# A change to a kernel

A Trainium2 kernel in raw Bass. Each change is traced through the code before it is run; then its result is given, and at the end why.

## The inputs

From the reference program:

~~~python
kernel_name = 'mk_adaln_d1_jaxref_r8_967b26'
~~~

The reference program's inputs, by name, type and shape:

~~~text
L0_attn_x: float32 [1, 2048, 128]
L0_attn_w_qkv: float32 [384, 128]
L0_attn_w_gated: float32 [128, 128]
L0_attn_w_proj: float32 [128, 128]
L0_attn_gn_weight: float32 [128]
L0_attn_gn_bias: float32 [128]
L0_ffn_weight_q: int8 [128, 128]
L0_ffn_weight_scale: float32 [128]
L0_ffn_bias: float32 [128]
L0_c: float32 [1, 128]
L0_wmod: float32 [128, 768]
~~~

## The kernel

This version passes the check below. Parts that the changes do not touch are left out, as marked.

~~~python
from contextlib import ExitStack
import numpy as np
import concourse.bass as bass
from concourse import mybir
F32 = mybir.dt.float32
BF16 = mybir.dt.bfloat16
I32 = mybir.dt.int32
ALU = mybir.AluOpType
ACT = mybir.ActivationFunctionType
AX = mybir.AxisListType
P = 128
T = 2048
C = 128
H, D = 16, 8
L = 32
NJ = P // L
NG = H // NJ
TILES = T // P
GT = 2
GROUPS = TILES // GT
GW = GT * P
NC = GW // L
EARLY = 4
BLOCKS = GT * NJ + 1
LN_EPS = 1e-5
Q_EPS = 1e-6
Q_MAX = 127.0
ROUND = 12582912.0
WIDTHS = dict(ident=P, rope=GT * 4 * C, carry=P, mask=L, kmask=L, jmask=NJ, until=NJ, heads=P)
# ... lines 30 to 33 left out
CONSTS = _n
def constants():
# ... lines 36 to 42 left out
    def frame(fn, sign):
        return fn(t[:, None] * freq[None, :])[:, None, :] * growth[None] ** (sign * t[:, None, None])
    def table(first, second):
        return np.stack([first, second], axis=2).reshape(GT, P, C)
    cq, sq, ck, sk = frame(np.cos, 1.0), frame(np.sin, 1.0), frame(np.cos, -1.0), frame(np.sin, -1.0)
    scale = D ** -0.5
    rope = np.concatenate([scale * table(cq, cq), table(ck, ck), scale * table(-sq, sq), table(-sk, sk)], axis=2)
    carry = np.zeros((H, 2, D // 2, H, 2, D // 2))
    for h in range(H):
# ... lines 52 to 57 left out
    c = {
        "ident": np.eye(P),
        "rope": rope.transpose(1, 0, 2).reshape(P, GT * 4 * C),
        "carry": carry.reshape(P, P),
        "mask": np.arange(L)[None, :] >= (p % L)[:, None],
# ... lines 63 to 68 left out
def build(nc, x, wqkvg, wproj, gn, wq8, frow, wmod, consts, out):
    with ExitStack() as ctx:
        def sb(name, shape, dt=F32):
            return ctx.enter_context(nc.sbuf_tensor(name, shape, dt))
        def sem(name):
            return ctx.enter_context(nc.semaphore(name))
        X = sb("X", [P, TILES, C])
        K = sb("K", [P, CONSTS])
# ... lines 77 to 102 left out
        wpart = sb("wpart", [C, 3, C], BF16)
        st1 = sb("st1", [P, TILES, 9])
        mv1 = sb("mv1", [P, TILES, 2])
        rs1 = sb("rs1", [P, TILES])
        XN = sb("XN", [P, 2, GT, C])
        HTR = sb("HTR", [C, GT, NJ, NJ, L])
        HT = sb("HT", [C, GROUPS, GW])
        SG = sb("SG", [C, T])
        T1 = sb("T1", [P, 2, 2 * C])
        T2 = sb("T2", [P, 2, 2 * C])
        QK = sb("QK", [P, 2, GT, 2 * C])
        QG = sb("QG", [C, 2, NG, GW])
        KX = sb("KX", [C, 2, NC, NJ, L])
        VX = sb("VX", [P, 3, NJ, GT * NG, NJ, D])
        VB = sb("VB", [P, 2, NJ, GT, C])
        AM = sb("AM", [P, 3, NJ * P])
        SC = sb("SC", [C, 2, BLOCKS, L])
        PV = sb("PV", [C, 2, BLOCKS, L])
        Y = sb("Y", [C, T])
        SGY = sb("SGY", [C, T])
# ... lines 123 to 129 left out
        WA = sb("WA", [C, C])
        WB = sb("WB", [C, C])
# ... lines 132 to 134 left out
        XB = sb("XB", [P, GROUPS, GT, C])
        st2 = sb("st2", [P, TILES, 9])
        mv2 = sb("mv2", [P, TILES, 2])
        rs2 = sb("rs2", [P, TILES])
        nb2 = sb("nb2", [P, TILES])
        Z = sb("Z", [P, 2, GT, C])
        ZC = sb("ZC", [P, 2, GT, C])
        H2 = sb("H2", [P, 3, GT, C])
        am = sb("am", [P, TILES])
        xs = sb("xs", [P, TILES])
        rx = sb("rx", [P, TILES])
        U = sb("U", [P, 2, GT, C])
        rbias = sb("rbias", [P, 2])
        XQ = sb("XQ", [C, 2, GW], BF16)
        OUT = sb("OUT", [P, GROUPS, GT, C])
        def bank(name):
            return ctx.enter_context(nc.psum_tensor(name, [P, 512], F32))
# ... lines 152 to 166 left out
        rope_loaded = [sem("rope_loaded0"), sem("rope_loaded1")]
        ht_tile, ht_first, v_first, qg_first = sem("ht_tile"), sem("ht_first"), sem("v_first"), sem("qg_first")
        st1_ready, vb_zeroed, qg1_zeroed = sem("st1_ready"), sem("vb_zeroed"), sem("qg1_zeroed")
        consts_loaded = sem("consts_loaded")
# ... lines 171 to 182 left out
        xn_ready, ht_psum, ht_ready = sem("xn_ready"), sem("ht_psum"), sem("ht_ready")
        qkv_psum, v_psum = sem("qkv_psum"), sem("v_psum")
        g_psum, g_ready = sem("g_psum"), sem("g_ready")
        rope_parts, qk_ready, vb_ready = sem("rope_parts"), sem("qk_ready"), sem("vb_ready")
        kt_psum, kx_ready = sem("kt_psum"), sem("kx_ready")
        qg_ready = sem("qg_ready")
        v_stored = [sem("v_stored0"), sem("v_stored1")]
        htr_ready, vx_first, vx_psum = sem("htr_ready"), sem("vx_first"), sem("vx_psum")
        vx_loaded = [sem(f"vx_loaded{b}") for b in range(3)]
        warm_zeroed = sem("warm_zeroed")
        states_zeroed = sem("states_zeroed")
        kv_psum, states_ready = sem("kv_psum"), sem("states_ready")
        prefix_ready, pv_zeroed = sem("prefix_ready"), sem("pv_zeroed")
        a_psum, a_ready, y_partial = sem("a_psum"), sem("a_ready"), sem("y_partial")
        y_psum, y_ready, gn_stats = sem("y_psum"), sem("y_ready"), sem("gn_stats")
        gn_step, gn_psum, gn_ve, gn_rstd = sem("gn_step"), sem("gn_psum"), sem("gn_ve"), sem("gn_rstd")
        gate_ready, prep_step = sem("gate_ready"), sem("prep_step")
# ... lines 200 to 211 left out
        values = nc.dram_tensor("values", (GROUPS, L, NJ * GW), F32, kind="Internal").ap()
# ... lines 213 to 216 left out
        def _(sp):
            def load_x(g, n):
                t = slice(GT * g, GT * (g + n))
                sp.dma_start(X[:, t, :], x_tiles[:, t, :]).then_inc(x_loaded[g], 16)
# ... lines 221 to 232 left out
            sp.dma_start(Frow[:].rearrange("p a c -> p (a c)"), frow.partition_broadcast(P)).then_inc(out_weights_loaded, 16)
            def store_v(g):
                b = g % 2
                sp.wait_ge(vb_ready, GT * g)
                sp.dma_start(values[g].rearrange("s (m x) -> m s x", m=NJ), VB[:, b, NJ - 1].rearrange("p i c -> p (i c)"))\
                    .then_inc(v_stored[b], 16)
            def load_v(g):
# ... lines 240 to 248 left out
                for j in range(NJ):
                    sp.dma_start(VX[L * j:L * j + L, b, :, :, j, :].rearrange("p m n e -> p (m n) e"), parts[j])\
                        .then_inc(vx_loaded[b], 16)
            store_v(1)
            for g in range(1, GROUPS):
                load_v(g)
# ... lines 255 to 264 left out
        def _(pool):
# ... lines 266 to 271 left out
            def ln1_root(g):
                t = slice(GT * g, GT * g + GT)
                pool.wait_ge(ln1_mv, GT * (g + 1))
                pool.tensor_tensor(rs1[:, t], mv1[:, t, 1], expo[:], ALU.pow).then_inc(ln1_rstd, 1)
            def center(g):
                pool.wait_ge(ln1_rstd, g + 1)
                if g == 2:
                    pool.wait_ge(ht_tile, GT)
                else:
                    pool.wait_ge(ht_psum, g - 2)
                for i in range(GT):
                    n = GT * g + i
                    pool.tensor_scalar(XN[:, g % 2, i, :], X[:, n, :], mv1[:, n, 0:1], rs1[:, n:n + 1],
                                       ALU.subtract, ALU.mult).then_inc(xn_ready, 1)
            def repeat_first(i):
                pool.wait_ge(ht_first, i + 1)
                tokens = HT[:, 0, P * i:P * i + P].rearrange("p (m t) -> p m t", m=NJ)
                pool.tensor_copy(HTR[:, i], tokens[:, :, None, :].to_broadcast([C, NJ, NJ, L])).then_inc(htr_ready, 1)
            def ln2_root(g):
                t = slice(GT * g, GT * g + GT)
                pool.wait_ge(ln2_mv, GT * (g + 1))
                pool.tensor_tensor(rs2[:, t], mv2[:, t, 1], expo[:], ALU.pow).then_inc(ln2_rstd, 1)
            def add_rotations(g, i):
                n = GT * g + i
                pool.wait_ge(rope_parts, 2 * (n + 1))
                if g >= 2:
                    pool.wait_ge(kv_psum, g - 1)
                pool.tensor_tensor(QK[:, g % 2, i, :], T1[:, n % 2, :], T2[:, n % 2, :], ALU.add).then_inc(qk_ready, 1)
            def gate_y(g):
                pool.wait_ge(y_ready, g + 1)
                pool.wait_ge(g_ready, g + 1)
                t = slice(GW * g, GW * g + GW)
                pool.tensor_tensor(SGY[:, t], Y[:, t], SG[:, t], ALU.mult).then_inc(gated_y, 1)
            def gated_weights():
                pool.wait_ge(gate_ready, 2)
                pool.tensor_tensor(gscale[:], Frow[:, 0, :], gate[:, 1, :], ALU.mult).then_inc(prep_step, 1)
                pool.tensor_tensor(WpG[:], Wp[:], gate[:, 0, :], ALU.mult).then_inc(prep_step, 1)
                pool.tensor_tensor(gbias[:], Frow[:, 1, :], gate[:, 1, :], ALU.mult).then_inc(gates_ready, 1)
                pool.wait_ge(prep_step, 1)
                pool.tensor_tensor(wf[:], wf0[:], gscale[:], ALU.mult).then_inc(prep_step, 1)
            def normed_weights():
                pool.wait_ge(prep_step, 2)
                pool.tensor_scalar(WpW[:], WpG[:], Gn[:, 0:1], None, ALU.mult).then_inc(gates_ready, 1)
                pool.tensor_scalar(WpB[:], WpG[:], Gn[:, 1:2], None, ALU.mult).then_inc(gates_ready, 1)
            def split_weights(k):
                part, rest, after = [(0, wf, wf1), (1, wf1, wf2), (2, wf2, None)][k]
                pool.wait_ge(prep_step, 3 + 2 * k)
                ins = pool.tensor_copy(wpart[:, part, :], rest[:])
                if after is None:
                    ins.then_inc(gates_ready, 1)
                else:
                    ins.then_inc(prep_step, 1)
                    pool.wait_ge(prep_step, 4 + 2 * k)
                    pool.tensor_tensor(after[:], rest[:], wpart[:, part, :], ALU.subtract).then_inc(prep_step, 1)
            pool.memset(QG[:, 0], 0.0).then_inc(qg_zeroed, 1)
            pool.memset(st2[:, :, 6:8], 0.0)
            pool.memset(st2[:, :, 8:9], C * LN_EPS)
            pool.memset(gst[:, 6 * GROUPS:6 * GROUPS + 2], 0.0)
            pool.memset(gst[:, 6 * GROUPS + 2:6 * GROUPS + 3], T * LN_EPS).then_inc(eps_ready, 1)
            ln1_root(0)
            ln1_root(1)
            repeat_first(0)
            add_rotations(0, 0)
            repeat_first(1)
            ln1_root(2)
            center(2)
            add_rotations(1, 0)
            add_rotations(1, 1)
            ln1_root(3)
            for g in range(GROUPS):
                if g + 3 < GROUPS:
                    center(g + 3)
                if g + 2 < GROUPS:
                    add_rotations(g + 2, 0)
                    add_rotations(g + 2, 1)
                if 1 <= g <= EARLY:
                    gate_y(g - 1)
                if g + 4 < GROUPS:
                    ln1_root(g + 4)
                if g == 3:
                    gated_weights()
                if g == 4:
                    normed_weights()
                if g in (5, 6, 7):
                    split_weights(g - 5)
            pool.wait_ge(gn_ve, 1)
            pool.tensor_tensor(grs[:], gve[:], expo[:, 0:1], ALU.pow).then_inc(gn_rstd, 1)
            def add_bias(g):
                pool.wait_ge(x2_ready, g + 1)
                pool.tensor_tensor(XB[:, g], X2[:, g], gbias[:, None, :].to_broadcast([P, GT, C]),
                                   ALU.add).then_inc(xb_ready, 1)
            def add_shift(g):
                pool.wait_ge(zc_ready, g + 1)
                if g >= 3:
                    pool.wait_ge(u_ready, GT * (g - 2))
                pool.tensor_tensor(H2[:, g % 3], ZC[:, g % 2], mrow[:, 1:2, :].to_broadcast([P, GT, C]), ALU.add)\
                    .then_inc(h2_ready, 1)
            pool.wait_ge(wb_ready, 1)
            for g in range(EARLY + 2, GROUPS):
                gate_y(g)
            ln2_root(0)
            ln2_root(1)
            ln2_root(2)
            for g in range(2, GROUPS - 1):
                add_shift(g - 2)
                add_bias(g - 2)
                ln2_root(g + 1)
            add_shift(GROUPS - 3)
            add_shift(GROUPS - 2)
            add_bias(GROUPS - 3)
            add_shift(GROUPS - 1)
            add_bias(GROUPS - 2)
            add_bias(GROUPS - 1)
        @block.scalar
        def _(act):
            act.dma_start(CWmod[:, 0:1 + 2 * C], wmod[:, 0:1 + 2 * C]).then_inc(mod_loaded, 16)
# ... lines 388 to 391 left out
            def norm_first(i):
                act.wait_ge(mcol_ready, 2)
                act.wait_ge(ht_tile, i + 1)
                act.activation(HT[:, 0, P * i:P * i + P], pF0[i][:, 0:P], ACT.Identity, bias=mcol[:, 0:1], scale=mcol[:, 1:2])\
                    .then_inc(ht_first, 1)
            def prefix_first():
                act.wait_ge(v_psum, GT)
                act.wait_ge(vb_zeroed, 1)
                for k in (NJ - 1, 0, 1, 2):
                    rows = slice(0, L * (k + 1))
                    act.copy(VB[rows, 0, k].rearrange("p i c -> p (i c)"), pA[1][rows, 0:GW]).then_inc(v_first, 1)
            def keep_rows():
                act.wait_ge(mod_psum, 2)
                act.copy(mrow[:], pA[0][:].rearrange("p (a c) -> p a c", a=4)).then_inc(mrow_ready, 1)
            def spread_v(i):
                act.wait_ge(vx_zeroed, 1)
                act.wait_ge(vx_psum, i + 1)
                for j in range(NJ):
                    rows = slice(L * j, L * j + L)
                    act.copy(VX[rows, 0, :, NG * i:NG * i + NG, j, :],
                             pV0[i][rows, :].rearrange("p (m n k e) -> p m n k e", m=NJ, n=NG, k=NJ)[:, :, :, j, :])\
                        .then_inc(vx_first, 1)
            def norm_in(g):
                act.wait_ge(ht_psum, g)
                act.activation(HT[:, g, :], pH[:, 0:GW], ACT.Identity, bias=mcol[:, 0:1], scale=mcol[:, 1:2])\
                    .then_inc(ht_ready, 1)
            def gate_in(g):
                act.wait_ge(g_psum, g + 1)
                act.activation(SG[:, GW * g:GW * g + GW], pH[:, GW:2 * GW], ACT.Silu).then_inc(g_ready, 1)
            def late_gates_in(k):
                act.wait_ge(g_psum, EARLY + 2 * (k + 1))
                t = GW * (EARLY + 2 * k)
                act.activation(SG[:, t:t + 2 * GW], pQ[k][:], ACT.Silu).then_inc(g_ready, 2)
            def spread_k(g):
                act.wait_ge(consts_loaded, 16)
                act.wait_ge(kt_psum, g + 1)
                if g >= 2:
                    act.wait_ge(a_psum, GT * (g - 1))
                for j in range(NJ):
                    act.activation(KX[:, g % 2, :, j, :], pK[:, GW:2 * GW].rearrange("p (n t) -> p n t", t=L), ACT.Copy,
                                   scale=const["jmask"][:, j:j + 1])\
                        .then_inc(kx_ready, 1)
            def spread_q(g):
                b = g % 2
                act.wait_ge(kt_psum, g + 1)
                if g == 1:
                    act.wait_ge(qg1_zeroed, 1)
                if g >= 2:
                    act.wait_ge(y_psum, g - 1)
                for q in range(NG):
                    rows = slice(L * q, L * q + L)
                    act.copy(QG[rows, b, q, :], pK[rows, 0:GW]).then_inc(qg_ready, 1)
            def keep_y(g):
                act.wait_ge(y_psum, g + 1)
                if g == GROUPS - 1:
                    act.wait_ge(gn_stats, GROUPS)
                act.copy(Y[:, GW * g:GW * g + GW], pY[:, 0:GW]).then_inc(y_ready, 1)
            def store_v(g):
                b = g % 2
                act.wait_ge(vb_ready, GT * g)
                act.dma_start(values[g].rearrange("s (m x) -> m s x", m=NJ), VB[:, b, NJ - 1].rearrange("p i c -> p (i c)"))\
                    .then_inc(v_stored[b], 16)
            norm_first(0)
            norm_first(1)
            norm_in(1)
            prefix_first()
            spread_k(0)
            keep_rows()
            spread_v(0)
            spread_v(1)
            for g in range(GROUPS):
                if g >= 1:
                    keep_y(g - 1)
                    if g + 1 < GROUPS:
                        store_v(g + 1)
                if g == 0:
                    norm_in(2)
                if g + 1 < GROUPS:
                    spread_q(g + 1)
                    spread_k(g + 1)
                if g + 3 < GROUPS:
                    norm_in(g + 3)
                if g < EARLY:
                    gate_in(g)
            keep_y(GROUPS - 1)
            def keep_x2(g):
                act.wait_ge(ln2_stats, GT * (g + 1))
                act.copy(X2[:, g], pP[g % 4][:, 0:GW].rearrange("p (i c) -> p i c", i=GT)).then_inc(x2_ready, 1)
            def normed_x(g):
                act.wait_ge(x2_ready, g + 1)
                act.wait_ge(nb2_ready, g + 1)
                if g >= 2:
                    act.wait_ge(zc_ready, g - 1)
                for i in range(GT):
                    n = GT * g + i
                    act.activation(Z[:, g % 2, i, :], X2[:, g, i, :], ACT.Identity, bias=nb2[:, n:n + 1],
                                   scale=rs2[:, n:n + 1]).then_inc(z_ready, 1)
            def quantize(g):
                b = g % 2
                act.wait_ge(rx_ready, g + 1)
                if g >= 2:
                    act.wait_ge(u_psum, g - 1)
                for i in range(GT):
                    n = GT * g + i
                    act.activation(U[:, b, i, :], H2[:, g % 3, i, :], ACT.Identity, bias=rbias[:, 0:1],
                                   scale=rx[:, n:n + 1]).then_inc(u_ready, 1)
            def unbias_tile(i):
                act.wait_ge(u_psum, GROUPS - 1 + i + 1)
                act.activation(XQ[:, (GROUPS - 1) % 2, P * i:P * i + P], pT[i][:, 0:P], ACT.Identity,
                               bias=rbias[:, 1:2]).then_inc(xq_ready, 1)
            def unbias(g):
                b = g % 2
                act.wait_ge(u_psum, g + 1)
                if g >= 2:
                    act.wait_ge(ffn_psum, g - 1)
                act.activation(XQ[:, b, :], pU[b][:, 0:GW], ACT.Identity, bias=rbias[:, 1:2]).then_inc(xq_ready, 1)
# ... lines 508 to 533 left out
        def _(dve):
            def ln1(g):
                dve.wait_ge(x_loaded[g], 16)
                dve.wait_ge(st1_ready, 1)
                for i in range(GT):
                    n = GT * g + i
                    dve.bn_stats(st1[:, n, 0:6], X[:, n, :]).then_inc(ln1_stats, 1)
                for i in range(GT):
                    n = GT * g + i
                    dve.wait_ge(ln1_stats, n + 1)
                    dve.bn_aggr(mv1[:, n, :], st1[:, n, :]).then_inc(ln1_mv, 1)
            def ln1_apply(g):
                dve.wait_ge(ln1_rstd, g + 1)
                for i in range(GT):
                    n = GT * g + i
                    dve.tensor_scalar(XN[:, g % 2, i, :], X[:, n, :], mv1[:, n, 0:1], rs1[:, n:n + 1],
                                      ALU.subtract, ALU.mult).then_inc(xn_first, 1)
            def rope(g, i):
                dve.wait_ge(rope_loaded[i], 16)
                n = GT * g + i
                ps = pQ[n % 2]
                dve.wait_ge(qkv_psum, n + 1)
                if n >= 2:
                    dve.wait_ge(qk_ready, n - 1)
                dve.tensor_tensor(T1[:, n % 2, :], ps[:, 0:2 * C], const["rope"][:, 4 * C * i:4 * C * i + 2 * C], ALU.mult).then_inc(rope_parts, 1)
                by_half = lambda u: u.rearrange("p (h r i) -> p h r i", r=2, i=D // 2)
                dve.tensor_tensor(by_half(T2[:, n % 2, :]), by_half(ps[:, 0:2 * C])[:, :, ::-1, :],
                                  by_half(const["rope"][:, 4 * C * i + 2 * C:4 * C * i + 4 * C]), ALU.mult).then_inc(rope_parts, 1)
            def prefix_v(g, i):
                b, n = g % 2, GT * g + i
                dve.wait_ge(consts_loaded, 16)
                if i == 0 and g >= 2:
                    dve.wait_ge(kv_psum, g - 1)
                    if g >= 3:
                        dve.wait_ge(v_stored[b], 16 * ((g - 1) // 2))
                dve.tensor_tensor(VB[:, b, :, i, :], pQ[n % 2][:, None, 2 * C:3 * C].to_broadcast([P, NJ, C]),
                                  const["until"][:, :, None].to_broadcast([P, NJ, C]), ALU.mult).then_inc(vb_ready, 1)
            def prefixes(g):
                dve.wait_ge(kv_psum, g + 1)
                if g >= 2:
                    dve.wait_ge(states_ready, GT * (g - 1))
                dve.tensor_tensor(PV[:, g % 2, 1:BLOCKS, :], pR[:, 0:GW].rearrange("p (k e) -> p k e", e=L),
                                  const["kmask"][:, None, :].to_broadcast([C, GT * NJ, L]), ALU.mult).then_inc(prefix_ready, 1)
            def states(g, i):
                b = g % 2
                if i == 0:
                    dve.wait_ge(prefix_ready, g + 1)
                    if g < 2:
                        dve.wait_ge(pv_zeroed, 1)
                    if g >= 2:
                        dve.wait_ge(y_psum, g - 1)
                    dve.tensor_tensor(SC[:, b, 0:NJ + 1, :], pR[:, None, GW:GW + L].to_broadcast([C, NJ + 1, L]),
                                      PV[:, b, 0:NJ + 1, :], ALU.add).then_inc(states_ready, 1)
                else:
                    dve.wait_ge(states_ready, GT * g + 1)
                    dve.tensor_tensor(SC[:, b, NJ + 1:BLOCKS, :], SC[:, b, NJ:NJ + 1, :].to_broadcast([C, NJ, L]),
                                      PV[:, b, NJ + 1:BLOCKS, :], ALU.add).then_inc(states_ready, 1)
            def mask_scores(n):
                dve.wait_ge(a_psum, n + 1)
                if n >= 3:
                    dve.wait_ge(y_partial, n - 2)
                dve.tensor_tensor(AM[:, n % 3, :].rearrange("p (m t) -> p m t", t=L),
                                  pA[n % 2][:].rearrange("p (m t) -> p m t", t=L),
                                  const["mask"][:, None, :].to_broadcast([P, NJ * NG, L]), ALU.mult)\
                    .then_inc(a_ready, 1)
            def group_stats(g):
                dve.wait_ge(y_ready, g + 1)
                dve.bn_stats(gst[:, 6 * g:6 * g + 6], Y[:, GW * g:GW * g + GW]).then_inc(gn_stats, 1)
            def gates(k):
                raw = mrow[:, ::3, :]
                if k == 0:
                    dve.wait_ge(mrow_ready, 1)
                    dve.scalar_tensor_tensor(gate_abs[:], raw, -1.0, raw, ALU.mult, ALU.max).then_inc(mod_step, 1)
                    dve.tensor_scalar(gate_sgn[:], raw, 0.0, 2.0, ALU.is_ge, ALU.mult).then_inc(mod_step, 1)
                elif k == 1:
                    dve.tensor_scalar(cb1[:], mrow[:, 2, :], 1.0, None, ALU.add)
                    dve.wait_ge(mod_step, 2)
                    dve.tensor_scalar(gate_big[:], gate_abs[:], 0.25, None, ALU.max).then_inc(mod_step, 1)
                else:
                    dve.wait_ge(mod_step, 3)
                    dve.scalar_tensor_tensor(gate[:], gate_sgn[:], -1.0, gate_big[:], ALU.add, ALU.mult)\
                        .then_inc(gate_ready, 1)
                    dve.wait_ge(out_weights_loaded, 16 * 4)
                    dve.tensor_copy(wf0[:], W8[:]).then_inc(gate_ready, 1)
            dve.memset(warm[:], 0.0).then_inc(warm_zeroed, 1)
            dve.memset(SC[:, 1, BLOCKS - 1, :], 0.0).then_inc(states_zeroed, 1)
            dve.memset(PV[:, :, 0, :], 0.0).then_inc(pv_zeroed, 1)
            dve.memset(QG[:, 1], 0.0).then_inc(qg1_zeroed, 1)
            dve.memset(VB[:, 0, 0:NJ - 1], 0.0).then_inc(vb_zeroed, 1)
            ln1(0)
            ln1(1)
            dve.wait_ge(mod_psum, 1)
            dve.tensor_copy(mcol[:, 0:1], pA[0][:, 0:1]).then_inc(mcol_ready, 1)
            dve.tensor_scalar(mcol[:, 1:2], pA[0][:, 1:2], 1.0, None, ALU.add).then_inc(mcol_ready, 1)
            ln1_apply(0)
            ln1_apply(1)
            dve.memset(VX[:, 2], 0.0).then_inc(vx2_zeroed, 1)
            def add_second():
                dve.wait_ge(rope_parts, 2 * GT)
                dve.wait_ge(qk_ready, 1)
                dve.tensor_tensor(QK[:, 0, 1, :], T1[:, 1, :], T2[:, 1, :], ALU.add).then_inc(qk_ready, 1)
            def spread_first():
                dve.wait_ge(kt_psum, 1)
                dve.wait_ge(qg_zeroed, 1)
                for q in range(NG):
                    rows = slice(L * q, L * q + L)
                    dve.tensor_copy(QG[rows, 0, q, :], pH[rows, GW:2 * GW]).then_inc(qg_first, 1)
            rope(0, 0)
            rope(0, 1)
            add_second()
            ln1(2)
            spread_first()
            rope(1, 0)
            rope(1, 1)
            prefix_v(1, 0)
            prefix_v(1, 1)
            for g in range(GROUPS):
                prefixes(g)
                states(g, 0)
                states(g, 1)
                mask_scores(GT * g)
                if g >= 1 and g + 2 < GROUPS:
                    rope(g + 2, 0)
                mask_scores(GT * g + 1)
                if g == 0:
                    ln1(3)
                    rope(2, 0)
                if g + 2 < GROUPS:
                    prefix_v(g + 2, 0)
                    rope(g + 2, 1)
                    prefix_v(g + 2, 1)
                if g >= 1:
                    group_stats(g - 1)
                if g + 4 < GROUPS:
                    ln1(g + 4)
                if g < 3:
                    gates(g)
            dve.wait_ge(y_psum, GROUPS)
            dve.bn_stats(gst[:, 6 * (GROUPS - 1):6 * GROUPS], pY[:, 0:GW]).then_inc(gn_stats, 1)
            dve.wait_ge(eps_ready, 1)
            dve.wait_ge(gn_stats, GROUPS)
            dve.bn_aggr(gmv[:, 0:2], gst[:]).then_inc(gn_step, 1)
            dve.wait_ge(gn_step, 1)
            dve.tensor_scalar(gmv[:, 2:3], gmv[:, 0:1], -1.0, None, ALU.mult).then_inc(gn_step, 1)
            dve.scalar_tensor_tensor(gmv[:, 1:2], gmv[:, 0:1], gmv[:, 0:1], gmv[:, 1:2], ALU.mult, ALU.add)\
                .then_inc(gn_step, 1)
            dve.wait_ge(gn_psum, 1)
            dve.tensor_copy(ghead[:], pR[:, 0:3]).then_inc(gn_step, 1)
            dve.tensor_tensor(nmw[:], pR[:, 2:3], Gn[:, 0:1], ALU.mult).then_inc(gn_step, 1)
            dve.wait_ge(gn_step, 4)
            dve.scalar_tensor_tensor(gve[:], ghead[:, 0:1], ghead[:, 2:3], ghead[:, 1:2], ALU.mult, ALU.add)\
                .then_inc(gn_ve, 1)
            dve.wait_ge(gn_step, 5)
            dve.wait_ge(gates_ready, 3)
            dve.tensor_scalar(WpN[:], WpG[:], nmw[:], None, ALU.mult).then_inc(gn_step, 1)
            dve.wait_ge(gn_step, 6)
            dve.wait_ge(gn_rstd, 1)
            dve.scalar_tensor_tensor(WB[:], WpN[:], grs[:], WpB[:], ALU.mult, ALU.add).then_inc(wb_ready, 1)
            def gate_y(g):
                dve.wait_ge(y_ready, g + 1)
                dve.wait_ge(g_ready, EARLY + 2)
                t = slice(GW * g, GW * g + GW)
                dve.tensor_tensor(SGY[:, t], Y[:, t], SG[:, t], ALU.mult).then_inc(gated_late, 1)
            for g in range(EARLY, EARLY + 2):
                gate_y(g)
            def shift(g):
                t = slice(GT * g, GT * g + GT)
                dve.wait_ge(ln2_rstd, g + 1)
                dve.scalar_tensor_tensor(nb2[:, t], mv2[:, t, 0], -1.0, rs2[:, t], ALU.mult, ALU.mult)\
                    .then_inc(nb2_ready, 1)
            def ln2(g):
                dve.wait_ge(proj_psum, g + 1)
                for i in range(GT):
                    dve.bn_stats(st2[:, GT * g + i, 0:6], pP[g % 4][:, P * i:P * i + P]).then_inc(ln2_stats, 1)
                for i in range(GT):
                    n = GT * g + i
                    dve.wait_ge(ln2_stats, n + 1)
                    dve.bn_aggr(mv2[:, n, :], st2[:, n, :]).then_inc(ln2_mv, 1)
            def modulate(g):
                dve.wait_ge(z_ready, GT * (g + 1))
                if g >= 2:
                    dve.wait_ge(h2_ready, g - 1)
                dve.tensor_tensor(ZC[:, g % 2], Z[:, g % 2], cb1[:, None, :].to_broadcast([P, GT, C]), ALU.mult)\
                    .then_inc(zc_ready, 1)
            def finish(g, i):
                b, n = g % 2, GT * g + i
                dve.wait_ge(ffn_psum, g + 1)
                dve.wait_ge(xb_ready, g + 1)
                dve.scalar_tensor_tensor(OUT[:, g, i, :], pF[b][:, P * i:P * i + P], xs[:, n:n + 1],
                                         XB[:, g, i, :], ALU.mult, ALU.add).then_inc(out_ready, 1)
            def absmax(g):
                t = slice(GT * g, GT * g + GT)
                dve.wait_ge(h2_ready, g + 1)
                dve.tensor_reduce(am[:, t], H2[:, g % 3], AX.X, ALU.max, apply_absolute_value=True)\
                    .then_inc(amax_ready, 1)
            def scale(g):
                t = slice(GT * g, GT * g + GT)
                dve.wait_ge(amax_ready, g + 1)
                dve.tensor_scalar(xs[:, t], am[:, t], Q_EPS, 1.0 / Q_MAX, ALU.max, ALU.mult).then_inc(xs_ready, 1)
            def inverse(g):
                t = slice(GT * g, GT * g + GT)
                dve.wait_ge(xs_ready, g + 1)
                dve.reciprocal(rx[:, t], xs[:, t]).then_inc(rx_ready, 1)
# ... lines 737 to 779 left out
        def _(pe):
            ident = const["ident"]
            def keep_warm(n, at=pA[0]):
                for _ in range(n):
                    pe.matmul(at[:, 0:P], warm[:], warm[:], start=True, stop=True)
            pe.wait_ge(warm_zeroed, 1)
            keep_warm(9)
            pe.wait_ge(mod_loaded, 16)
            pe.wait_ge(silu_ready, 1)
            pe.matmul(pA[0][:, 0:1], Wmod[:, 0:C], silu_c[:], start=True, stop=True)
            pe.matmul(pA[0][:, 1:2], Wmod[:, C:2 * C], silu_c[:], start=True, stop=True).then_inc(mod_psum, 1)
            def transpose_x(g):
                pe.wait_ge(ident_loaded, 16)
                if g == 1:
                    pe.wait_ge(xn_first, GT * 2)
                    pe.wait_ge(ht_first, 1)
                else:
                    pe.wait_ge(xn_ready, GT * (g - 1))
                    pe.wait_ge(ht_ready, g - 1)
                if g >= 4:
                    pe.wait_ge(g_ready, min(g - 3, EARLY))
                for i in range(GT):
                    ins = pe.transpose(pH[:, P * i:P * i + P], XN[:, g % 2, i, :], ident)
                ins.then_inc(ht_psum, 1)
            def project_qkv(g, i):
                n = GT * g + i
                pe.wait_ge(ht_ready, g)
                if g == 1:
                    pe.wait_ge(rope_parts, 2 * (n - 1))
                else:
                    pe.wait_ge(vb_ready, n - 1 - GT)
                tokens = HT[:, g, P * i:P * i + P]
                pe.matmul(pQ[n % 2][:, 0:3 * C], tokens, Wqkv[:], start=True, stop=True).then_inc(qkv_psum, 1)
            def project_gate(g):
                pe.wait_ge(ht_ready, min(g + 2, GROUPS - 1))
                if g >= 1:
                    pe.wait_ge(g_ready, g)
                pe.matmul(pH[:, GW:2 * GW], Wg[:], HT[:, g, :], start=True, stop=True).then_inc(g_psum, 1)
            def late_gate(g):
                k, half = (g - EARLY) // 2, (g - EARLY) % 2
                pe.wait_ge(vb_ready, TILES - GT)
                pe.matmul(pQ[k][:, GW * half:GW * half + GW], Wg[:], HT[:, g, :], start=True, stop=True)\
                    .then_inc(g_psum, 1)
            def transpose_qk(g):
                b = g % 2
                pe.wait_ge(kx_ready, NJ * g)
                if g >= 2:
                    pe.wait_ge(qg_ready, NG * (g - 1))
                for i in range(GT):
                    pe.wait_ge(qk_ready, GT * g + i + 1)
                    ins = pe.transpose(pK[:, P * i:P * i + P], QK[:, b, i, 0:C], ident)
                for i in range(GT):
                    ins = pe.transpose(pK[:, GW + P * i:GW + P * i + P], QK[:, b, i, C:2 * C], ident)
                ins.then_inc(kt_psum, 1)
            def add_prefixes(g):
                b = g % 2
                if g == 0:
                    pe.wait_ge(v_first, NJ)
                else:
                    pe.wait_ge(vb_ready, GT * g)
                    pe.wait_ge(states_ready, GT * g)
                for i in range(GT):
                    for q in range(NG):
                        ch = slice(L * q, L * q + L)
                        pe.matmul(pR[ch, P * i:P * i + P], QK[:, b, i, C + L * q:C + L * q + L], VB[:, b, :, i, ch],
                                  start=True, stop=True, skip_group_check=True)
            def carry_state(g):
                if g == 0:
                    pe.wait_ge(states_zeroed, 1)
                pe.matmul(pR[:, GW:GW + L], const["carry"], SC[:, (g - 1) % 2, BLOCKS - 1, :],
                          start=True, stop=True, skip_group_check=True).then_inc(kv_psum, 1)
            def scores(g, i):
                b, n = g % 2, GT * g + i
                if n == 0:
                    pe.wait_ge(mrow_ready, 1)
                elif n == 1:
                    pe.wait_ge(v_first, NJ)
                else:
                    pe.wait_ge(a_ready, n - 1)
                for m in range(NJ):
                    t = slice(P * i + L * m, P * i + L * m + L)
                    ins = pe.matmul(pA[n % 2][:, P * m:P * m + P],
                                    KX[:, b, NJ * i + m, :, :].rearrange("p j s -> p (j s)"), QG[:, b, :, t],
                                    start=True, stop=True)
                ins.then_inc(a_psum, 1)
            def times_v(g, i):
                n = GT * g + i
                pe.wait_ge(a_ready, n + 1)
                for m in range(NJ):
                    k = NJ * i + m
                    for q in range(NG):
                        ins = pe.matmul(pY[L * q:L * q + L, L * k:L * k + L],
                                        VX[:, g % 3, m, NG * i + q].rearrange("p j e -> p (j e)"),
                                        AM[:, n % 3, P * m + L * q:P * m + L * q + L],
                                        start=(k == 0), stop=False, skip_group_check=True)
                ins.then_inc(y_partial, 1)
            def times_states(g, i):
                b = g % 2
                pe.wait_ge(states_ready, GT * g + i + 1)
                for m in range(NJ):
                    k = NJ * i + m
                    for q in range(NG):
                        ins = pe.matmul(pY[L * q:L * q + L, L * k:L * k + L], SC[:, b, NJ * i + m, :],
                                        QG[:, b, q, L * k:L * k + L], start=False, stop=True, skip_group_check=True)
                if i == GT - 1:
                    ins.then_inc(y_psum, 1)
            def transpose_first(i):
                pe.wait_ge(ident_loaded, 16)
                pe.wait_ge(xn_first, i + 1)
                pe.transpose(pF0[i][:, 0:P], XN[:, 0, i, :], ident).then_inc(ht_tile, 1)
            def project_first(i):
                pe.wait_ge(weights_loaded, 16)
                pe.wait_ge(ht_first, i + 1)
                tokens = HT[:, 0, P * i:P * i + P]
                pe.matmul(pQ[i][:, 0:2 * C], tokens, Wqkv[:, 0:2 * C], start=True, stop=True).then_inc(qkv_psum, 1)
                pe.matmul(pA[1][:, P * i:P * i + P], tokens, Wqkv[:, 2 * C:3 * C], start=True, stop=True).then_inc(v_psum, 1)
            def transpose_qk_first(i):
                pe.wait_ge(qk_ready, i + 1)
                pe.wait_ge(ht_ready, 1)
                pe.transpose(pH[:, GW + P * i:GW + P * i + P], QK[:, 0, i, 0:C], ident)
                ins = pe.transpose(pK[:, GW + P * i:GW + P * i + P], QK[:, 0, i, C:2 * C], ident)
                if i == GT - 1:
                    ins.then_inc(kt_psum, 1)
            def values_first(i):
                pe.wait_ge(htr_ready, i + 1)
                if i == 1:
                    pe.wait_ge(qg_first, NG)
                for m in range(NJ):
                    ins = pe.matmul(pV0[i][:, P * m:P * m + P], HTR[:, i, m].rearrange("p j t -> p (j t)"), Wqkv[:, 2 * C:3 * C],
                                    start=True, stop=True)
                ins.then_inc(vx_psum, 1)
            keep_warm(2, pR)
            transpose_first(0)
            transpose_first(1)
            keep_warm(1, pR)
            project_first(0)
            project_first(1)
            transpose_x(1)
            pe.wait_ge(mod_rows_loaded, 16)
            pe.matmul(pA[0][:], silu_c[:].to_broadcast([C, P]), Wmod[:, 2 * C:6 * C], start=True, stop=True).then_inc(mod_psum, 1)
            transpose_qk_first(0)
            transpose_qk_first(1)
            values_first(0)
            project_qkv(1, 0)
            project_qkv(1, 1)
            pe.wait_ge(consts_loaded, 16)
            add_prefixes(0)
            carry_state(0)
            for g in range(GROUPS):
                b = g % 2
                if g == 0:
                    pe.wait_ge(qg_first, NG)
                else:
                    pe.wait_ge(qg_ready, NG * g)
                pe.wait_ge(kx_ready, NJ * (g + 1))
                scores(g, 0)
                if g == 0:
                    values_first(1)
                    scores(g, 1)
                    transpose_qk(g + 1)
                    pe.wait_ge(vx_first, GT * NJ)
                    transpose_x(2)
                else:
                    if g + 1 < GROUPS:
                        transpose_qk(g + 1)
                    if g + 2 < GROUPS:
                        project_qkv(g + 2, 0)
                    scores(g, 1)
                if g >= 1:
                    pe.wait_ge(y_ready, g)
                if g >= 1:
                    pe.wait_ge(vx_loaded[g % 3], 16 * NJ * ((g + 2) // 3))
                times_v(g, 0)
                times_states(g, 0)
                if g == 0:
                    project_qkv(g + 2, 0)
                if g + 2 < GROUPS:
                    project_qkv(g + 2, 1)
                if g < EARLY:
                    project_gate(g)
                if g + 3 < GROUPS and g >= 1:
                    transpose_x(g + 3)
                times_v(g, 1)
                times_states(g, 1)
                if g == 0:
                    transpose_x(3)
                if g + 1 < GROUPS:
                    add_prefixes(g + 1)
                    carry_state(g + 1)
            def residual(g):
                b = g % 4
                if g == 2:
                    pe.wait_ge(y_ready, GROUPS)
                if g == 3:
                    pe.wait_ge(ht_ready, GROUPS - 1)
                if g >= 4:
                    pe.wait_ge(x2_ready, g - 3)
                pe.matmul(pP[b][:, 0:GW], ident, X[:, GT * g:GT * g + GT, :].rearrange("p i c -> p (i c)"),
                          start=True, stop=False, skip_group_check=True)
            def project_out(g):
                b = g % 4
                if g < EARLY:
                    pe.wait_ge(gated_y, g + 1)
                elif g < EARLY + 2:
                    pe.wait_ge(gated_late, g - EARLY + 1)
                else:
                    pe.wait_ge(gated_y, g - 1)
                for i in range(GT):
                    t = slice(GW * g + P * i, GW * g + P * i + P)
                    dst = pP[b][:, P * i:P * i + P]
                    pe.matmul(dst, SG[:, t], WB[:], start=False, stop=False, skip_group_check=True)
                    ins = pe.matmul(dst, SGY[:, t], WA[:], start=False, stop=True, skip_group_check=True)
                ins.then_inc(proj_psum, 1)
            def transpose_u(g):
                b = g % 2
                pe.wait_ge(u_ready, GT * (g + 1))
                if g >= 2:
                    pe.wait_ge(xq_ready, g - 1)
                for i in range(GT):
                    ins = pe.transpose(pU[b][:, P * i:P * i + P], U[:, b, i, :], ident)
                ins.then_inc(u_psum, 1)
            def feed_forward(g):
                b = g % 2
                pe.wait_ge(xq_ready, g + 1)
                if g >= 2:
                    pe.wait_ge(out_ready, GT * (g - 1))
                for i in range(GT):
                    for w in range(3):
                        ins = pe.matmul(pF[b][:, P * i:P * i + P], XQ[:, b, P * i:P * i + P], wpart[:, w, :],
                                        start=(w == 0), stop=(w == 2))
                ins.then_inc(ffn_psum, 1)
            late_gate(EARLY)
            late_gate(EARLY + 1)
            residual(3)
            pe.wait_ge(gn_step, 3)
            pe.matmul(pR[:, 0:3], const["heads"], gmv[:], start=True, stop=True).then_inc(gn_psum, 1)
            late_gate(EARLY + 2)
            late_gate(EARLY + 3)
            residual(0)
            residual(1)
# ... lines 1020 to 1037 left out
            def transpose_tile(i):
                pe.wait_ge(u_ready, GT * (GROUPS - 1) + i + 1)
                pe.wait_ge(x2_ready, GROUPS)
                pe.transpose(pT[i][:, 0:P], U[:, (GROUPS - 1) % 2, i, :], ident).then_inc(u_psum, 1)
            def feed_forward_tile(i):
                pe.wait_ge(xq_ready, GROUPS - 1 + i + 1)
                for w in range(3):
                    ins = pe.matmul(pL[i][:, 0:P], XQ[:, (GROUPS - 1) % 2, P * i:P * i + P], wpart[:, w, :],
                                    start=(w == 0), stop=(w == 2))
                ins.then_inc(ffn_psum, 1)
# ... lines 1048 to 1052 left out
def kernel(**inputs):
# ... lines 1054 to 1070 left out
    args = [nc.dram_tensor(k, v.shape, mybir.dt.from_np(v.dtype), kind="ExternalInput").ap() for k, v in arrays.items()]
    out = nc.dram_tensor("out", (T, C), F32, kind="ExternalOutput").ap()
# ... lines 1073 to 1076 left out
~~~

## The check

Each version is built for the chip and then run in the instruction-level simulator with its race detector on. The run must end, and the outputs must be finite and agree with the reference within bounds. A version can fail by a data race, a semaphore race, a deadlock, NaN or inf, wrong values, a read of memory that it has not written, or a refusal by the build. The simulator fills memory that was never written with NaN and refuses most reads of bytes that still belong to an earlier tile.

## Change 1, to the kernel above

~~~diff
--- before.py
+++ after.py
@@ -348,12 +348,11 @@
                     gate_y(g - 1)
                 if g + 4 < GROUPS:
                     ln1_root(g + 4)
-                if g == 3:
+                if g == 6:
                     gated_weights()
-                if g == 4:
                     normed_weights()
-                if g in (5, 6, 7):
-                    split_weights(g - 5)
+            for k in range(3):
+                split_weights(k)
             pool.wait_ge(gn_ve, 1)
             pool.tensor_tensor(grs[:], gve[:], expo[:, 0:1], ALU.pow).then_inc(gn_rstd, 1)
             def add_bias(g):
@@ -462,17 +461,22 @@
             for g in range(GROUPS):
                 if g >= 1:
                     keep_y(g - 1)
-                    if g + 1 < GROUPS:
+                    if g + 1 < GROUPS - 1:
                         store_v(g + 1)
                 if g == 0:
                     norm_in(2)
                 if g + 1 < GROUPS:
                     spread_q(g + 1)
+                if 1 <= g < EARLY:
+                    gate_in(g)
+                if g + 1 < GROUPS:
                     spread_k(g + 1)
                 if g + 3 < GROUPS:
                     norm_in(g + 3)
-                if g < EARLY:
-                    gate_in(g)
+                if g == 0:
+                    gate_in(0)
+                if g + 2 == GROUPS - 1:
+                    store_v(GROUPS - 1)
             keep_y(GROUPS - 1)
             def keep_x2(g):
                 act.wait_ge(ln2_stats, GT * (g + 1))
@@ -562,6 +566,7 @@
             def prefix_v(g, i):
                 b, n = g % 2, GT * g + i
                 dve.wait_ge(consts_loaded, 16)
+                dve.wait_ge(qkv_psum, n + 1)
                 if i == 0 and g >= 2:
                     dve.wait_ge(kv_psum, g - 1)
                     if g >= 3:
@@ -648,26 +653,41 @@
             prefix_v(1, 0)
             prefix_v(1, 1)
             for g in range(GROUPS):
+                n = GT * g
                 prefixes(g)
                 states(g, 0)
-                states(g, 1)
-                mask_scores(GT * g)
-                if g >= 1 and g + 2 < GROUPS:
-                    rope(g + 2, 0)
-                mask_scores(GT * g + 1)
                 if g == 0:
+                    states(g, 1)
+                    mask_scores(n)
+                    mask_scores(n + 1)
                     ln1(3)
                     rope(2, 0)
-                if g + 2 < GROUPS:
-                    prefix_v(g + 2, 0)
-                    rope(g + 2, 1)
-                    prefix_v(g + 2, 1)
-                if g >= 1:
-                    group_stats(g - 1)
+                    prefix_v(2, 0)
+                    rope(2, 1)
+                    prefix_v(2, 1)
+                    ln1(4)
+                    continue
+                mask_scores(n)
+                states(g, 1)
+                group_stats(g - 1)
                 if g + 4 < GROUPS:
                     ln1(g + 4)
-                if g < 3:
-                    gates(g)
+                if g + 2 < GROUPS - 1:
+                    prefix_v(g + 2, 0)
+                    rope(g + 2, 0)
+                    mask_scores(n + 1)
+                    prefix_v(g + 2, 1)
+                    rope(g + 2, 1)
+                elif g + 2 < GROUPS:
+                    prefix_v(g + 2, 0)
+                    prefix_v(g + 2, 1)
+                    rope(g + 2, 0)
+                    mask_scores(n + 1)
+                    rope(g + 2, 1)
+                else:
+                    mask_scores(n + 1)
+                if 4 <= g < 7:
+                    gates(g - 4)
             dve.wait_ge(y_psum, GROUPS)
             dve.bn_stats(gst[:, 6 * (GROUPS - 1):6 * GROUPS], pY[:, 0:GW]).then_inc(gn_stats, 1)
             dve.wait_ge(eps_ready, 1)
@@ -808,6 +828,7 @@
                     pe.wait_ge(rope_parts, 2 * (n - 1))
                 else:
                     pe.wait_ge(vb_ready, n - 1 - GT)
+                    pe.wait_ge(rope_parts, 2 * (n - 1))
                 tokens = HT[:, g, P * i:P * i + P]
                 pe.matmul(pQ[n % 2][:, 0:3 * C], tokens, Wqkv[:], start=True, stop=True).then_inc(qkv_psum, 1)
             def project_gate(g):
@@ -818,6 +839,7 @@
             def late_gate(g):
                 k, half = (g - EARLY) // 2, (g - EARLY) % 2
                 pe.wait_ge(vb_ready, TILES - GT)
+                pe.wait_ge(rope_parts, 2 * TILES)
                 pe.matmul(pQ[k][:, GW * half:GW * half + GW], Wg[:], HT[:, g, :], start=True, stop=True)\
                     .then_inc(g_psum, 1)
             def transpose_qk(g):
@@ -925,44 +947,55 @@
             pe.wait_ge(consts_loaded, 16)
             add_prefixes(0)
             carry_state(0)
-            for g in range(GROUPS):
-                b = g % 2
-                if g == 0:
-                    pe.wait_ge(qg_first, NG)
-                else:
-                    pe.wait_ge(qg_ready, NG * g)
+            def values_here(g):
+                pe.wait_ge(y_ready, g)
+                pe.wait_ge(vx_loaded[g % 3], 16 * NJ * ((g + 2) // 3))
+            pe.wait_ge(qg_first, NG)
+            pe.wait_ge(kx_ready, NJ)
+            scores(0, 0)
+            values_first(1)
+            scores(0, 1)
+            transpose_qk(1)
+            pe.wait_ge(vx_first, GT * NJ)
+            transpose_x(2)
+            times_v(0, 0)
+            times_states(0, 0)
+            project_qkv(2, 0)
+            project_qkv(2, 1)
+            project_gate(0)
+            times_v(0, 1)
+            times_states(0, 1)
+            transpose_x(3)
+            add_prefixes(1)
+            carry_state(1)
+            for g in range(1, GROUPS):
+                pe.wait_ge(qg_ready, NG * g)
                 pe.wait_ge(kx_ready, NJ * (g + 1))
                 scores(g, 0)
-                if g == 0:
-                    values_first(1)
+                if g + 1 < GROUPS:
+                    transpose_qk(g + 1)
+                if g + 2 < GROUPS - 1:
+                    if g < EARLY:
+                        project_gate(g)
+                    values_here(g)
+                    times_v(g, 0)
+                    times_states(g, 0)
+                    project_qkv(g + 2, 0)
                     scores(g, 1)
-                    transpose_qk(g + 1)
-                    pe.wait_ge(vx_first, GT * NJ)
-                    transpose_x(2)
+                    project_qkv(g + 2, 1)
+                    if g < EARLY:
+                        pe.wait_ge(g_ready, g + 1)
+                    transpose_x(g + 3)
                 else:
-                    if g + 1 < GROUPS:
-                        transpose_qk(g + 1)
                     if g + 2 < GROUPS:
                         project_qkv(g + 2, 0)
+                        project_qkv(g + 2, 1)
                     scores(g, 1)
-                if g >= 1:
-                    pe.wait_ge(y_ready, g)
-                if g >= 1:
-                    pe.wait_ge(vx_loaded[g % 3], 16 * NJ * ((g + 2) // 3))
-                times_v(g, 0)
-                times_states(g, 0)
-                if g == 0:
-                    project_qkv(g + 2, 0)
-                if g + 2 < GROUPS:
-                    project_qkv(g + 2, 1)
-                if g < EARLY:
-                    project_gate(g)
-                if g + 3 < GROUPS and g >= 1:
-                    transpose_x(g + 3)
+                    values_here(g)
+                    times_v(g, 0)
+                    times_states(g, 0)
                 times_v(g, 1)
                 times_states(g, 1)
-                if g == 0:
-                    transpose_x(3)
                 if g + 1 < GROUPS:
                     add_prefixes(g + 1)
                     carry_state(g + 1)
~~~

### Trace

1. The diff, hunk by hunk.
   - Pool: `gated_weights` moves from trip 3 to 6 and `normed_weights` from 4 to 6. The three `split_weights` run after the loop (`gate_ready`, `prep_step`, `gates_ready`).
   - Activation: `store_v(7)` moves from trip 6 to the end of trip 5. `gate_in(1..3)` moves ahead of `spread_k` and `norm_in` (pH, SG, `g_ready`).
   - `prefix_v` gains `dve.wait_ge(qkv_psum, n + 1)`.
   - Vector loop: trip 0 ends in `continue`. Later trips put `states(g, 1)` after the first mask and `prefix_v` before `rope`; `gates` run on trips 4 to 6.
   - `project_qkv` and `late_gate` gain `rope_parts` waits (pQ).
   - TensorE loop: trip 0 is unrolled. On trips 1 to 4 values, qkv and scores are reordered, and on trips 1 to 3 also the gate projection, with a `g_ready` wait before `transpose_x`. On trips 5 to 7 both qkv projections come first.
   - No buffer or shape changes.

2. Constants: NJ=4, NG=4, GROUPS=8, TILES=16, GT=2, EARLY=4, BLOCKS=9. Parts of `load_v`, the tail loops and the PSUM aliases are left out, and nothing is assumed about them.

3. Trip 0, old against new. TensorE's old trip 0 was scores(0,0), values_first(1), scores(0,1), transpose_qk(1), transpose_x(2), times(0,0), qkv(2,0), qkv(2,1), gate(0), times(0,1), transpose_x(3), add_prefixes(1), carry_state(1). The unrolled text is the same, with the `qg_first`, `kx_ready` and `vx_first` waits kept. Vector's trip 0 also keeps its order and loses only `gates(0)`. `continue` drops no `group_stats`, since that began at g=1.

4. Can `prefix_v` read pQ before it is written, now that `rope` no longer precedes it? Tile n increments `qkv_psum` to n+1: project_first gives 1 and 2, then qkv(1,0) gives 3. The new wait of n+1 is exactly that, so the read is ordered.

5. Can a projection overwrite pQ while a reader remains? Tile n reuses the bank of n-2. `vb_ready` starts at prefix_v(1,0), so tile k leaves it at k-1; for k=n-2 that is n-3, which equals `n - 1 - GT`. `rope_parts` after tile n-2 is 2(n-1), the new wait. With n=7: `vb_ready` 4 and `rope_parts` 12. With n=15: 12 and 28. Both readers are covered, so the swap is safe. For n=2 and 3 the older tiles were read only by `rope`. `late_gate` waits for `vb_ready` 14 and `rope_parts` 32, the final totals.

6. Is there a cycle between Vector and TensorE in trip 1?
   - Vector: prefixes(1) at `kv_psum` 2, states(1,0), mask(2), states(1,1), group_stats(0) at `y_ready` 1, ln1(5), prefix_v(3,0) at `qkv_psum` 7.
   - TensorE: scores(1,0), transpose_qk(2), gate(1), values_here(1), times_v(1,0) at `a_ready` 3, times_states(1,0) at `states_ready` 3, qkv(3,0) at `vb_ready` 3 and `rope_parts` 10. All of those come from Vector work before prefix_v(3,0).
   - Then rope(3,0), and mask(3) needs `a_psum` 4 from scores(1,1), which waits only for `a_ready` 2. qkv(3,1) needs `vb_ready` 4 and `rope_parts` 12, both from trip 0. It then feeds prefix_v(3,1) and rope(3,1). No cycle arises.

7. Does Activation join a cycle? In trip 1: keep_y(0) at `y_psum` 1, store_v(2) at `vb_ready` 4, spread_q(2) at `kt_psum` 3, gate_in(1) at `g_psum` 2. TensorE reaches gate(1) after transpose_qk(2), needing `ht_ready` 3 and `g_ready` 1, both from Activation's trip 0. In that trip norm_in(3) precedes gate_in(0) and needs only transpose_x(3). Next, spread_k(2) needs `a_psum` 2, and norm_in(4) needs transpose_x(4), which waits for `g_ready` 2, already issued by then. `xn_ready` 6 comes from Pool's center(4); its ln1_root(4) needs ln1(4), on Vector's trip 0. This link also holds.

8. pH holds transposes in columns 0:256 and gates in 256:512, one bank. The Trainium skill's PSUM page says an engine read against a TensorE write in the same bank and quadrant collides even at disjoint columns. Formerly norm_in(g+3) preceded gate_in(g) on Activation, so transpose_x(g+3) finished before the gate read. With the order reversed, is transpose_x(4) free to write during gate_in(1)? `transpose_x` itself waits only for `g_ready` 1, which would be too little. The added `pe.wait_ge(g_ready, g + 1)` gives 2 on trip 1, 3 on trip 2 and 4 on trip 3. In the other direction, project_gate(g) waits for `ht_ready` g+2, so norm_in(3) is over before gate(1). On trip 4 transpose_x(7) waits for `g_ready` 4. The collision is excluded.

9. Middle and last trips. Trip 4: Vector prefix_v(6,0), rope(6,0), mask(9), prefix_v(6,1), rope(6,1), against TensorE qkv(6,0), scores(4,1), qkv(6,1), in matching order. Trip 5: TensorE does qkv(7,0) and qkv(7,1) with waits 11/26 and 12/28, met by trip 4's Vector work. Vector does prefix_v(7,0), prefix_v(7,1), rope(7,0), mask(11), rope(7,1). scores(5,1) needs `a_ready` 10, from mask(9), so mask(11) gets its `a_psum` 12. transpose_qk(7) on trip 6 needs `qk_ready` 16, fed by Pool's trip 5 after rope(7,1). Trips 6 and 7 project nothing.

10. store_v(7) earlier: it waits for `vb_ready` 14, reached by prefix_v(7,1) on Vector's trip 5. That trip waits for `v_stored[1]` 48 (stores 1, 3, 5) and `y_ready` 5, both issued by Activation earlier. Could its increment satisfy an earlier wait early? Vector already saw 48 before `vb_ready` 14, so it cannot substitute for store 5. The store reads VB[:, 1], last written by prefix_v(7).

11. State and score buffers. add_prefixes(g+1) waits for `states_ready` 2(g+1), so moving `states(g, 1)` leaves carry_state's source ready. mask(2g+1) uses AM slot (2g+1)%3 and waits for `y_partial` 2g-1, already produced on the previous trip. scores(g,1) waits for `a_ready` 2g, and times_v(g,1) still waits for 2g+2. times_v(g,0) waits for `y_ready` g through `values_here`, so pY is not restarted under keep_y.

12. Gates. Vector runs gates(0), (1), (2) on trips 4, 5, 6; `mod_step` goes 2 then 3, and `gate_ready` reaches 2. Pool waits on trip 6, after its last add_rotations(7) in trip 5, so nothing Vector needs through trip 6 lies behind that wait. `prep_step` runs 1, 2, 3, then 4 to 7 as the splits demand 3, 5, 7. `gates_ready` 3 still means gbias, WpW and WpB, before the split's fourth. Pool's following `gn_ve` wait depends on none of the splits, and Vector needs only `gates_ready` 3 first. No circular wait appears.

13. `group_stats` covers 0 to 6 on trips 1 to 7, and the final bn_stats makes `gn_stats` 8. keep_y(7) still waits for that 8, so the two readers of pY stay apart.

14. Weighing: arithmetic is unchanged, and each moved access keeps a producer wait. The riskiest new access is transpose_x(4) into pH beside gate_in(1), closed by `pe.wait_ge(g_ready, g + 1)`; next is pQ reuse, closed by `pe.wait_ge(rope_parts, 2 * (n - 1))`. Residual doubt lies in left-out lines. The forecast is a pass.

Verdict before the run: it passes the check (chance of passing: 90 in 100).

### Result

The version passed the check.

## Why change 1 passed

A near version failed with a data race:

~~~text
PsumBankConflict: PSUM bank conflict (core 0): DVE READ(pQ0) and the earlier PE WRITE(pQ0) both use PSUM bank 1, partitions 0-31, and nothing orders them: the earlier instruction is PE instruction #180 and engine DVE is only synchronized with PE instructions through #142.
Prior Instruction I-1420 :  PE Matmult wait:S[rope_parts]>=10 out=[dt.float32@pQ0_set:[[512, 128], [1, 384]]] in=[dt.float32@Wqkvg_set:[[512, 128], [1, 384]], dt.float32@HT_set+768:[[2048, 128], [1, 128]]] start_tensor_calc=True stop_tensor_calc=True tile_size=(128, 128) tile_position=(0, 0)  update:S[qkv_psum]++1
[cut]
~~~

From that version to this one:

~~~diff
--- before.py
+++ after.py
@@ -567,4 +567,5 @@
                 b, n = g % 2, GT * g + i
                 dve.wait_ge(consts_loaded, 16)
+                dve.wait_ge(qkv_psum, n + 1)
                 if i == 0 and g >= 2:
                     dve.wait_ge(kv_psum, g - 1)
~~~

The change would break, without its added wait, where `prefix_v(g + 2, 0)` moves ahead of `rope(g + 2, 0)`. In the kernel before the change `rope` ran first for each tile on the same Vector queue, and its `dve.wait_ge(qkv_psum, n + 1)` also covered the later `prefix_v` read of `pQ[n % 2]`. The reorder loses that cover; the line added to `prefix_v` restores it.

The near version differs only by lacking that line. Its message names a TensorE write of 384 columns into pQ0 with `wait:S[rope_parts]>=10`. In `project_qkv`, `2 * (n - 1)` = 10 gives n = 6, so the write is `project_qkv(3, 0)`. The message shows only `DVE READ(pQ0)`; the reader is likely `prefix_v(3, 0)`, first on Vector's trip 1 to touch that tile. Nothing before it there waits for that matmul: `mask_scores(2)` needs `a_psum` 3, from scores issued earlier. With the line it waits for `qkv_psum` 7, which that matmul supplies.

The deciding rule comes from the message and agrees with the Trainium skill's PSUM page: a TensorE write and a Vector read of one bank and quadrant must be ordered.

On a chip. No chip run of this version is shown, and a pass in the simulator leaves that open.

The trace in hindsight. The forecast was right, and step 4 decided it: tile n leaves `qkv_psum` at n+1, the value `prefix_v` now waits for. Step 5's reverse direction recounts correctly: n=7 waits for 4 and 12, n=15 for 12 and 28. Step 8's `g_ready` values 2, 3 and 4 are right too.

Step 12 has a slip: "Vector needs only `gates_ready` 3 first". The instruction that increments `gn_ve` is issued before `dve.wait_ge(gates_ready, 3)`, so `gn_ve` needs no `gates_ready` at all; the conclusion of no cycle stands.

Step 10 says that Activation issued what `v_stored[1]` 48 and `y_ready` 5 need. Of stores 1, 3 and 5, store 1 is issued by the `store_v(1)` in the `sp` block; it comes before that block's load loop, so the conclusion stands. Step 1's "On trips 5 to 7 both qkv projections come first" holds for trip 5 alone, and there only after `scores(g, 0)` and `transpose_qk(g + 1)`; step 9 has it right that trips 6 and 7 project nothing.

Step 14 ranks pH and pQ reuse as the riskiest and omits the `qkv_psum` wait that the near version shows to be needed. The pass settles, for the simulator, the doubt about left-out lines.

To carry over. When a reorder puts one reader of a PSUM tile ahead of another on the same engine, check whether the moved reader was relying on the other's wait for the producing matmul, and that it now carries that wait with the right count.
